# A change to a kernel

A Trainium2 kernel in raw Bass. Each change is traced through the code before it is run; then its result is given, and at the end why.

## The inputs

The reference program's inputs, by name, type and shape:

~~~text
x: float32 [8, 256, 128]
ctx_1024: float32 [8, 64, 128]
mask_BxSxS2_bk0: bool [8, 256, 64]
L0_xattn_ln1_g: float32 [128]
L0_xattn_ln1_b: float32 [128]
L0_xattn_ln2_g: float32 [128]
L0_xattn_ln2_b: float32 [128]
L0_xattn_ln3_g: float32 [128]
L0_xattn_ln3_b: float32 [128]
L0_xattn_a1_wq: float32 [128, 128]
L0_xattn_a1_wk: float32 [128, 128]
L0_xattn_a1_wv: float32 [128, 128]
L0_xattn_a1_wo: float32 [128, 128]
L0_xattn_a1_bo: float32 [128]
L0_xattn_a2_wq: float32 [128, 128]
L0_xattn_a2_wk: float32 [128, 128]
L0_xattn_a2_wv: float32 [128, 128]
L0_xattn_a2_wo: float32 [128, 128]
L0_xattn_a2_bo: float32 [128]
L0_xattn_ff_w1: float32 [128, 1024]
L0_xattn_ff_b1: float32 [1024]
L0_xattn_ff_w2: float32 [512, 128]
L0_xattn_ff_b2: float32 [128]
L0_xattn_d_q1: float32 [1]
L0_xattn_d_k1: float32 [1]
L0_xattn_d_v1: float32 [1]
L0_xattn_d_w1: float32 [1]
L0_xattn_d_q2: float32 [1]
L0_xattn_d_k2: float32 [1]
L0_xattn_d_v2: float32 [1]
L0_xattn_d_w2: float32 [1]
L1_xattn_qn_w: float32 [128]
L1_xattn_qn_b: float32 [128]
L1_xattn_cn_w: float32 [128]
L1_xattn_cn_b: float32 [128]
L1_xattn_n2_w: float32 [128]
L1_xattn_n2_b: float32 [128]
L1_xattn_q_w: float32 [128, 128]
L1_xattn_kv_w: float32 [128, 256]
L1_xattn_proj_w: float32 [128, 128]
L1_xattn_proj_b: float32 [128]
L1_xattn_fc1_w: float32 [128, 512]
L1_xattn_fc1_b: float32 [512]
L1_xattn_fc2_w: float32 [512, 128]
L1_xattn_fc2_b: float32 [128]
L2_xattn_W_qkv: float32 [384, 128]
L2_xattn_b_qkv: float32 [384]
L2_xattn_W_o: float32 [128, 128]
L2_xattn_b_o: float32 [128]
L2_xattn_ln_gamma: float32 [128]
L2_xattn_ln_beta: float32 [128]
L3_xattn_sa_wq: float32 [128, 128]
L3_xattn_sa_bq: float32 [128]
L3_xattn_sa_wk: float32 [128, 128]
L3_xattn_sa_bk: float32 [128]
L3_xattn_sa_wv: float32 [128, 128]
L3_xattn_sa_bv: float32 [128]
L3_xattn_sa_wo: float32 [128, 128]
L3_xattn_sa_bo: float32 [128]
L3_xattn_ca_wq: float32 [128, 128]
L3_xattn_ca_bq: float32 [128]
L3_xattn_ca_wk: float32 [128, 128]
L3_xattn_ca_bk: float32 [128]
L3_xattn_ca_wv: float32 [128, 128]
L3_xattn_ca_bv: float32 [128]
L3_xattn_ca_wo: float32 [128, 128]
L3_xattn_ca_bo: float32 [128]
L3_xattn_ln1_g: float32 [128]
L3_xattn_ln1_b: float32 [128]
L3_xattn_ln2_g: float32 [128]
L3_xattn_ln2_b: float32 [128]
L3_xattn_ln3_g: float32 [128]
L3_xattn_ln3_b: float32 [128]
L3_xattn_router_w: float32 [128, 8]
L3_xattn_router_b: float32 [8]
L3_xattn_e_w1: float32 [8, 128, 512]
L3_xattn_e_b1: float32 [8, 512]
L3_xattn_e_w2: float32 [8, 512, 128]
L3_xattn_e_b2: float32 [8, 128]
~~~

## The kernel

This version passes the check below. Parts that the changes do not touch are left out, as marked.

~~~python
from collections import Counter
from contextlib import ExitStack
import numpy as np
import concourse.bass as bass
from concourse import mybir
F32 = mybir.dt.float32
BF16 = mybir.dt.bfloat16
F16 = mybir.dt.float16
U8 = mybir.dt.uint8
I8 = mybir.dt.int8
ALU = mybir.AluOpType
ACT = mybir.ActivationFunctionType
AX = mybir.AxisListType
P = 128
NBATCH = 8
SEQ = 256
CTX = 64
D = 128
H = 16
# ... lines 20 to 29 left out
WEIGHT_SCALE = 64.0
# ... lines 31 to 33 left out
class Attention:
    def __init__(self, name, over_self, norm="pre", bias=True):
        self.name, self.over_self = name, over_self
# ... lines 37 to 41 left out
        self.units = NBATCH * self.per_batch
        self.steps = 2 * self.per_batch
        self.table, n, m, s = {}, 0, 0, 0
        for p in range(self.first, self.last + 1):
            for t in range(self.steps):
                for j, items in enumerate(self.rounds[t % self.per_batch]):
# ... lines 48 to 57 left out
    def batch(self, p, t, kind):
        return 2 * p + (t - self.delay.get(kind, 0)) // self.per_batch + self.ahead[kind]
# ... lines 60 to 64 left out
    def round(self, p, t, j):
        if t < 0:
            p, t = p - 1, t + self.steps
        if j >= len(self.rounds[t % self.per_batch]):
# ... lines 69 to 74 left out
    def rounds_before(self, p, t):
        if t < 0:
            p, t = p - 1, t + self.steps
        if isinstance(p, int):
            return 1 + self.ordinal(max((at[0] for key, at in self.table.items() if key < (p, t, 0)), default=-1))
        t = next(x for x in range(t, self.steps) if self.rounds[x % self.per_batch])
        return self.round(p, t, 0)[0]
# ... lines 82 to 109 left out
class QuantAttention(Attention):
# ... lines 111 to 114 left out
    def shape(self):
        self.heads = UNIT // self.keys
        self.per_batch = 2 * H // self.heads
# ... lines 118 to 162 left out
    CrossAttention("x2", norm="none"),
    SelfAttention("sa", norm="post"),
    CrossAttention("ca", norm="post"),
    FeedForward("moe", norm="post", experts=EXPERTS),
]
SQUARE = ["a1_q", "a1_k", "a1_v", "a1_o", "a2_q", "a2_k", "a2_v", "a2_o", "x1_v", "x1_o", "x2_v", "x2_o",
          "sa_v", "sa_o", "ca_v", "ca_o"]
STACKED = ["x1", "x2", "sa", "ca"]
EVICTED = {"T": "hT_made", "Q": "q_lo", "QK": "qk_lo", "G": "x_added", "V": "v_made", "K": "ctx_lo", "W": "ctx_valued",
           "C": "chunk_hT"}
COLUMNS = ["a1_g", "a1_b", "a2_g", "a2_b", "f0_g", "f0_b", "x1_g", "x1_b", "f1_g", "f1_b", "sa_g", "sa_b",
           "ca_g", "ca_b", "moe_g", "moe_b", "cn_g", "cn_b"]
ROWS = ["a1_o", "a2_o", "f0_o", "x1_o", "f1_o", "x2_o", "sa_o", "ca_o", "sa_g", "sa_b", "ca_g", "ca_b",
        "moe_g", "moe_b", "out_g", "out_b", "x2_v", "sa_v", "ca_v"]
POST = {"sa": "sa", "ca": "ca", "moe": "moe"}
LOAD_ORDER = ["x", "a", "rows", "x_rest", "b", "c", "ff", "moe"]
EXP1, EXP2 = 3, 18
BIASED = 8
HI_BY_VECTOR = 1
STEPS = ["q1", "k1", "v1", "w1", "q2", "k2", "v2", "w2"]
def counts(layer):
    if isinstance(layer, FeedForward):
        n = NCHUNK * layer.tiles
        c = dict(bn=NBATCH, stats=NBATCH, eps_added=NBATCH, rstd=NBATCH, z=NBATCH, x_based=NBATCH,
                 chunk_turned=NCHUNK, chunk_hT=NCHUNK, up=n, act=n, down=n if layer.experts > 1 else NCHUNK,
                 taken=NCHUNK * layer.experts)
        if layer.norm == "post":
            c["x_scaled"] = NBATCH
        if layer.gated:
            c["gated"] = n
        if layer.experts > 1:
            c.update(hT_part=2 * NCHUNK, u_hi=n // 4, split=n, chain=NCHUNK * layer.chain, routed=NCHUNK * 3, route_exp=NCHUNK * 2, logits=NCHUNK * 3)
        return c
    if isinstance(layer, CrossAttention):
        c = dict(t_done=NBATCH, q_done=NBATCH, g_done=NBATCH, hT_made=NBATCH, q_hi=NBATCH, q_lo=NBATCH, x_added=NBATCH,
                 x_based=NBATCH, scored=2 * layer.HALVES, scored_t=2 * layer.HALVES, context_out=NBATCH,
                 valued=2 * NBATCH, den_ready=NBATCH, context_ready=NBATCH, ctx_done=3, ctx_hi=1, ctx_lo=1,
                 ctx_keyed=1, ctx_keyed_v=1, ctx_valued=2)
        for name in ("maxed", "max_hi", "max_split", "max_turned", "max_landed", "exped"):
            c[name] = layer.HALVES
        if layer.norm != "none":
            for name in ("bn", "stats", "eps_added", "rstd", "z"):
                c[name] = NBATCH
        if layer.norm == "post":
            c["x_scaled"] = NBATCH
        c["shifted"] = NBATCH if layer.norm != "none" else 2
        return c
    if isinstance(layer, SelfAttention):
        n, banks = layer.UNITS, layer.UNITS * layer.banks
        c = dict(scored=banks, maxed=banks, scored_t=banks, exped=banks, max_scaled=n, max_hi=n, max_split=n,
                 max_turned=n, max_landed=n, valued=n, keyed=n, keyed_v=n)
        for name in ("t_done", "qk_done", "v_done", "g_done", "hT_made", "qk_hi", "qk_lo", "v_made", "x_added", "x_based",
                     "bn", "stats", "eps_added", "rstd", "shifted", "z", "x_scaled", "context_out", "den_ready",
                     "context_ready"):
            c[name] = NBATCH
        return c
    n = layer.units
# ... lines 220 to 226 stand in the diff
TOTAL, BASE = Counter(), []
for _layer in LAYERS:
    BASE.append(Counter(TOTAL))
    for _name, _count in counts(_layer).items():
        TOTAL[_name] += _count
SEMAPHORES = list(TOTAL)
def following(index):
    return (LAYERS[index + 1], BASE[index + 1]) if index + 1 < len(LAYERS) else None
A1, A2 = LAYERS[0], LAYERS[1]
JOINED = [(A1, A1.last, 0), (A2, -1, 1), (A1, A1.last, 1), (A2, -1, 2), (A1, A1.last, 2), (A2, -1, 3)]
JOINED += [x for t in range(4) for x in ((A1, A1.last, 3 + t), (A2, 0, t))]
LAST_ROUND = (A1.last, 6)
F0 = LAYERS[2]
TAIL = [(A2, 4, 0), (A2, 4, 1), (F0, 0, None), (A2, 4, 2), (F0, 0, 0), (A2, 4, 3), (F0, 0, 1), (A2, 5, 0), (F0, 0, 2),
        (A2, 5, 1), (F0, 0, 3)]
TURN_BEFORE = (4, 3)
A2.early = sum(key[:2] < (0, 3) for key in A2.table)
A1.late = (A1.table[(*LAST_ROUND, 0)][0], A2.early)
assert A1.late[0] == A1.total[0] - 1
F0, X1, F1, X2, SA, CA, MOE = LAYERS[2:]
def run_of(layer, first, last):
    return [(layer, n) for n in range(first, last + 1)]
def chunk_of(layer, c, *others):
    plan = []
    for k in range(layer.tiles):
        plan += [(layer, (c, k))] + [x for at, x in others if at == k]
    return plan + [(layer, (c, "end"))] + [x for at, x in others if at == "end"]
def context_of(layer):
    return [(layer, (name,)) for name in ("keys", "values0", "values1", "last")]
PLAN = [(F0, (0, "end"))] + chunk_of(F0, 1)
PLAN += chunk_of(F0, 2, *zip((0, 1, 2, 3), [(X1, ("norm",)), (X1, ("normed",))] + context_of(X1)[:2]))
PLAN += chunk_of(F0, 3, *zip((0, 1, 2, 2, 3, 3), context_of(X1)[2:] + run_of(X1, -4, -1)))
PLAN += run_of(X1, 0, 17) + [(F1, (0, "turn"))]
PLAN += chunk_of(F1, 0, (0, (X1, 19)), (2, (X1, 20)))
PLAN.insert(PLAN.index((F1, (0, 0))), (X1, 18))
PLAN += chunk_of(F1, 1, *zip(range(4), context_of(X2))) + chunk_of(F1, 2)
PLAN += chunk_of(F1, 3, *zip((0, 0, 1, 2, 3), run_of(X2, -4, 0)))
PLAN += run_of(X2, 1, 12) + run_of(SA, -9, -7) + run_of(X2, 13, 13) + run_of(SA, -6, -5) + run_of(X2, 14, 14)
PLAN += run_of(SA, -4, -3) + run_of(X2, 15, 16) + run_of(SA, -2, -1)
PLAN += [x for n in range(4) for x in ((X2, 17 + n), (SA, n))] + run_of(SA, 4, 24)
PLAN += [x for n in range(4) for x in ((SA, 25 + n), context_of(CA)[n])]
PLAN += [x for n in range(9) for x in ((CA, n - 4), (SA, 29 + n))] + run_of(CA, 5, 16)
HEAD = [(CA, 17), (MOE, (0, "turn")), (CA, 18), (MOE, (0, "route")), (CA, 19), (MOE, (0, "first")), (CA, 20)]
ROUND, _last = {}, {}
for _layer, _step in PLAN + HEAD:
    for _kind, _x in _layer.rounds_of(_step):
        if 0 <= _x < NBATCH:
            _bank = 0 if _layer is MOE else 1 - max(_last, key=lambda bank: _last[bank][1], default=1)
            ROUND[_layer.name, _kind, _x] = (_bank, _last.get(_bank, (None,))[0])
            _last[_bank] = ((_layer.name, _kind, _x), len(ROUND))
LAST_ON_SECOND = _last[1][0]
def evicted(key):
    name, kind, x = key
    base = BASE[[layer.name for layer in LAYERS].index(name)]
    return EVICTED[kind], base[EVICTED[kind]] + x + 1
def live(index, count=NBATCH):
    return not isinstance(index, int) or 0 <= index < count
def wait(eng, sem, value):
    if not isinstance(value, int) or value > 0:
        eng.wait_ge(sem, value)
# ... lines 287 to 293 left out
    after = following(LAYERS.index(L))
# ... lines 295 to 297 left out
def build(nc, ins, out):
    with ExitStack() as ctx:
# ... lines 300 to 303 left out
        X = sb("X", [P, NBATCH, 2, D])
# ... lines 305 to 312 left out
        score_scale = sb("score_scale", [P, 2])
        neg_scale = sb("neg_scale", [P, 2])
# ... lines 315 to 369 left out
        neg_raw = sb("neg_raw", [P, 4, H])
        neg_max = sb("neg_max", [P, 4, H])
# ... lines 372 to 408 left out
        S = {n: ctx.enter_context(nc.semaphore("s_" + n)) for n in SEMAPHORES}
# ... lines 410 to 453 left out
        LOADS = {
            "x": [(X[:, 0:2, :, :], x_in[:, 0:2])],
            "a": [(cols[:, :], ins["cols"]), (steps[:, :], ins["steps"].partition_broadcast(P)),
                  (ident[:, :], ins["ident"]), (picks[:, :], ins["picks"]),
                  (square[:, 0:squares, :], ins["square"][:, 0:squares])],
            "rows": [(rows[:, :, :].rearrange("p r d -> p (r d)"), ins["rows"].partition_broadcast(P))],
            "x_rest": [(X[:, 2:NBATCH, :, :], x_in[:, 2:NBATCH])],
            "b": [(square[:, squares:, :], ins["square"][:, squares:]), (ctxT[:, :, :, :], ins["ctxT"]),
                  (ctx_rows[:, :, :], ins["ctx_rows"]),
                  (causal_f[:, :, :], ins["causal"]), (mask_u8[:, :, :, :], ins["mask"]),
                  (maskT_u8[:, :, :], ins["maskT"]),
                  (stack_bias[:, :, :, :], ins["stack_bias"])],
            "c": [(plain[:, :, :, :].rearrange("p l w (q k) -> p (l w q) k", q=QUADS),
                   ins["stacked"].rearrange("p l w q k -> p (l w q) k")[:, :, 0:32])],
            "ff": [(ff0_up[:, :], ins["ff0_up"]), (ff0_down[:, :, :], ins["ff0_down"].rearrange("(t p) d -> p t d", p=P)),
                   (ff1_up[:, :], ins["ff1_up"]), (ff1_down[:, :, :], ins["ff1_down"].rearrange("(t p) d -> p t d", p=P)),
                   (ff_bias[:, :], ins["ff_bias"])],
            "moe": [(moe_up[:, :, :], ins["moe_up"].rearrange("e d f -> d e f")),
                    (moe_down[:, :, :, :], ins["moe_down"].rearrange("e (t p) d -> p e t d", p=P)),
                    (router_w[:, :], ins["router_w"]), (router_b[:, :], ins["router_b"].partition_broadcast(P)),
                    (moe_b2[:, :], ins["moe_b2"]), (ranks[:, :, :], ins["ranks"])],
        }
        N_LOADS = {k: 16 * len(v) for k, v in LOADS.items()}
        V_SETUP = 20
        block = ctx.enter_context(nc.Block())
        @block.sync
        def _(sp):
            for name in LOAD_ORDER:
                for dst, src in LOADS[name]:
                    sp.dma_start(dst, src).then_inc(loaded[name], 16)
            index = [L.name for L in LAYERS].index("sa")
            L, B = LAYERS[index], BASE[index]
            for n in range(L.UNITS):
                b, u = n // QUADS, n % QUADS
                src = slice(32 * u, 32 * u + 32)
                if u == 0:
                    sp.wait_ge(S["qk_lo"], B["qk_lo"] + b + 1)
                if n in (0, QUADS):
                    sp.wait_ge(S["scored_t"], B["scored_t"] - (8 if n == 0 else 0))
                if n >= QUADS:
                    sp.wait_ge(S["keyed"], B["keyed"] + n - QUADS + 1)
                    sp.wait_ge(S["keyed_v"], B["keyed_v"] + n - QUADS + 1)
                    sp.wait_ge(stacked[u], STACK * b)
                if n >= 2 * QUADS:
                    sp.wait_ge(S["scored_t"], B["scored_t"] + L.banks * (n - 2 * QUADS + 1))
                for x, part in enumerate((0, 1, 0)):
                    sp.dma_start(KS[32 * x:32 * x + 32, u, :], qk_parts[src, b % 2, 1, part, :]).then_inc(stacked[u], 16)
                for x, part in enumerate((0, 0, 1)):
                    sp.dma_start(QS[32 * x:32 * x + 32, b % 2, u, :], qk_parts[src, b % 2, 0, part, :])\
                      .then_inc(stacked[u], 16)
            out_v = out.rearrange("b (t p) d -> p b t d", p=P)
            with sp.Fori(0, NBATCH // 2) as i:
                for u in range(2):
                    b = 2 * i + u
                    sp.wait_ge(fin["done"], b + 1)
                    sp.dma_start(out_v[:, b, :, :], final[:, u, :, :]).then_inc(fin["stored"], 16)
            sp.wait_ge(fin["stored"], 16 * NBATCH)
        @block.tensor
        def _(pe):
            def quant_scores(L, B, p, t):
                n, u, b = L.steps * p + t, t % L.per_batch, t // L.per_batch % 2
                if not live(n, L.units):
# ... lines 516 to 522 stand in the diff
                tile = P * (u // 4 if L.over_self else u)
                dst = SC[t % 2]
                if L.over_self:
                    group = slice(32 * (u % 4), 32 * (u % 4) + 32)
                    for h in (0, 512):
                        if h:
                            wait(pe, S["exped"], B["exped"] + n - 1)
                        last = pe.matmul(dst[:, h:h + 512], QS[group, b, 0, tile:tile + P], KBD[group, b, h:h + 512],
                                         start=True, stop=True)
                else:
                    for g in range(2):
                        group = slice(64 * g, 64 * g + 64)
                        if g:
                            wait(pe, S["subbed"], B["subbed"] + n - 1)
                        last = pe.matmul(dst[:, 512 * g:512 * g + 512], QS[group, b, 0, tile:tile + P],
                                         KBD[group, b, 0:8 * CTX], start=True, stop=True)
                last.then_inc(S["scored"], 1)
            def quant_turn(L, B, p, t):
                t -= L.lag
                n, ring = L.steps * p + t, t % 4
                if not live(n, L.units):
                    return
                made = "normed" if L.over_self else "rounded"
                wait(pe, S[made], B[made] + n + 1)
                wait(pe, S["landed"], B["landed"] + n - 1)
                dst = TP[t % 2][:, :].bitcast(F16)
                for k in range(8):
                    last = pe.transpose(dst[:, P * k:P * k + P], E16[:, ring, P * k:P * k + P], ident16[:, :])
                last.then_inc(S["turned"], 1)
            def quant_values(L, B, p, t):
                t -= L.lag + 1
                n, u, b = L.steps * p + t, t % L.per_batch, t // L.per_batch % 2
                if not live(n, L.units):
                    return
                wait(pe, S["landed"], B["landed"] + n + 1)
                if u == 0:
                    wait(pe, S["context_out"], B["context_out"] + L.batch(p, t, "M"))
                    if not L.over_self:
                        wait(pe, S["v_cast"], B["v_cast"] + L.batch(p, t, "M") + 1)
                src, at = PT16[:, t % 2, :], P * (u // 4 if L.over_self else u)
                for j in range(2):
                    for g in range(4):
                        c = 256 * g + P * j
                        value = V16[:, b, j, 4 * g + u % 4, :] if L.over_self else VC16[:, b, 2 * g + j, :]
                        last = pe.matmul(CO[32 * g:32 * g + 32, at:at + P], value, src[:, c:c + P],
                                         start=(j == 0 and (u % 4 == 0 or not L.over_self)),
                                         stop=(j == 1 and (u % 4 == 3 or not L.over_self)), skip_group_check=True)
                last.then_inc(S["valued"], 1)
            def query_scores(L, B, n, k):
                if not live(n, L.UNITS):
                    return
                u, b = n % QUADS, n // QUADS
                if k == 0:
                    pe.wait_ge(stacked[u], STACK * (b + 1))
                    pe.wait_ge(S["keyed"], B["keyed"] + n + 1)
                    pe.wait_ge(S["keyed_v"], B["keyed_v"] + n + 1)
                m = L.banks * n + k
                dst = SQ[m % 2]
                wait(pe, S["maxed"], B["maxed"] + max(m - 1, 0))
                keys = KBD[0:96, b % 2, UNIT * u:UNIT * u + UNIT].rearrange("p (g k) -> p g k", g=4)
                i, heads, kn = (0, slice(0, 4), P) if k == 0 else (1, slice(2 * k - 2, 2 * k), SEQ)
                view = dst.rearrange("p (g k) -> p g k", k=kn)
                pe.matmul(view, QS[0:96, b % 2, u, P * i:P * i + P], keys[:, heads, 0:kn], start=True, stop=False,
# ... lines 586 to 597 left out
            def turn_parts(L, B, n, ring):
# ... lines 599 to 602 left out
                for i in range(2):
                    last = pe.transpose(TP[0][:, :].bitcast(BF16)[:, P * i:P * i + P], max_parts[:, ring, i, :],
                                        ident_b[:, :])
                last.then_inc(S["max_turned"], 1)
            def key_scores(L, B, n, k):
# ... lines 608 to 614 left out
                kt, heads, qn = (0, range(2 * k, 2 * k + 2), SEQ) if k < 2 else (1, range(4), P)
                view = SK[m % 2].rearrange("p (g q) -> p g q", q=qn)
                for i, g in enumerate(heads):
# ... lines 618 to 670 left out
            def half_scores(L, B, n):
                if not live(n, L.HALVES):
                    return
                b, a, ring = n // 2, n % 2, n // 2 % 4
# ... lines 675 to 684 left out
                wait(pe, S["maxed"], B["maxed"] + n)
# ... lines 686 to 690 left out
                for i in range(2):
                    for part, (q, k) in enumerate(((0, 0), (0, 1), (1, 0))):
                        for x in range(2):
                            group = slice(32 * (2 * a + x), 32 * (2 * a + x) + 32)
                            last = pe.matmul(SQ[x][:, 256 * i:256 * i + 256], q_parts[group, ring, q, P * i:P * i + P],
# ... lines 696 to 700 left out
            def half_keys(L, B, n):
                if not live(n, L.HALVES):
                    return
                b, a, ring = n // 2, n % 2, n // 2 % 4
# ... lines 705 to 712 left out
                for j in range(2):
                    for part, (q, k) in enumerate(((0, 0), (0, 1), (1, 0))):
                        for x in range(2):
                            group = slice(32 * (2 * a + x), 32 * (2 * a + x) + 32)
                            pe.matmul(SK[x][:, 256 * j:256 * j + 256],
                                      KCTX[group, b, k, 2 * j:2 * j + 2, :].rearrange("p g k -> p (g k)"),
                                      q_parts[group, ring, q, :], start=(not L.masked and j == 0 and part == 0),
# ... lines 720 to 741 left out
            def cross_round(L, B, kind, x):
# ... lines 743 to 746 left out
                if kind == "T":
# ... lines 748 to 751 left out
                    for i in range(2):
                        src = X[:, x, i, :] if L.norm == "none" else z[:, x % 2, i, :]
# ... lines 754 to 807 left out
            def round_of(L, B, p, t, j):
# ... lines 809 to 811 left out
                wait(pe, S["round_free"], B["round_free"] + at[0])
                bank = RD
                items = [x for x in L.rounds[t % L.per_batch][j] if live(L.batch(p, t, x[0][0]))]
# ... lines 815 to 839 left out
            BANK_READERS = ("exped", "maxed", "subbed", "landed", "max_landed", "context_out", "round_free", "act",
                            "hT_made", "q_lo", "qk_lo", "v_made", "x_added", "ctx_lo", "ctx_valued", "gated", "taken", "chunk_hT", "routed")
            def early_chunk(L, c, k):
                B = BASE[LAYERS.index(L)]
                if k is None:
                    pe.wait_ge(S["round_free"], B["round_free"] - 2)
# ... lines 846 to 850 left out
            def quant_step(L, p, t):
# ... lines 852 to 856 left out
                B, n_rounds = BASE[LAYERS.index(L)], len(L.rounds[t % L.per_batch])
# ... lines 858 to 876 left out
            def up(L, B, c, k):
# ... lines 878 to 882 left out
                if L is F1 and c == 0 and k < 2:
                    pe.wait_ge(S["exped" if k else "maxed"], B["exped" if k else "maxed"])
# ... lines 885 to 928 left out
            def experts(L, B):
# ... lines 930 to 977 left out
                    last.then_inc(S["logits"], 1)
                def chunk(c, following):
                    for k in range(L.tiles):
                        if not (isinstance(c, int) and c == 0 and k < 2):
                            up(c, k)
                        if k == 16:
                            turn_combine(c)
                        if k == 22:
                            expert_bias(c)
                        if k == 26 and following:
                            chunk_turn(L, B, c + 1)
                        if k == 30 and following:
                            router(c + 1)
                        if k > 1:
                            down(c, k - 2)
                    down(c, L.tiles - 2)
                    down(c, L.tiles - 1)
                def head(c, k):
                    if k == "turn":
                        pe.wait_ge(loaded["moe"], N_LOADS["moe"])
                        chunk_turn(L, B, c)
                    if k == "route":
                        pe.wait_ge(S["context_out"], B["context_out"])
                        router(c)
                    if k == "first":
                        pe.wait_ge(weights_split, 6 * EXPERTS)
                        pe.wait_ge(S["maxed"], B["maxed"])
                        pe.wait_ge(S["exped"], B["exped"])
                        up(c, 0)
                        up(c, 1)
                for layer, step in HEAD:
                    if layer is L:
                        head(*step)
                    else:
                        plan_step(layer, step)
                chunk(0, True)
                with pe.Fori(1, NCHUNK - 1) as c:
                    chunk(c, True)
                chunk(NCHUNK - 1, False)
            pe.wait_ge(loaded["a"], N_LOADS["a"])
            pe.wait_ge(setup_v, V_SETUP)
            pe.wait_ge(regrouped, 1)
            for i, L in enumerate((A1, A2)):
                if L is A2:
                    pe.wait_ge(loaded["b"], N_LOADS["b"])
                    pe.wait_ge(loaded["ff"], N_LOADS["ff"])
                attention(L, BASE[i])
            for s in BANK_READERS:
                if s != "chunk_hT":
                    wait(pe, S[s], BASE[2][s])
            for L, step in PLAN:
                plan_step(L, step)
            experts(MOE, BASE[-1])
        @block.scalar
        def _(act):
            def quant_exps(L, B, p, t):
                n, ring = L.steps * p + t, t % 4
                if not live(n, L.units):
# ... lines 1036 to 1043 stand in the diff
                                          bias=neg_max[:, ring, h:h + 1], scale=scale,
                                          accum_out=row_sum[:, ring, h:h + 1])
                    if h == (1 if L.over_self else BIASED - 1):
                        last.then_inc(S["exped_half"], 1)
                if not L.over_self:
                    act.wait_ge(S["subbed"], B["subbed"] + n + 1)
                    rest = E[:, ring, CTX * BIASED:]
                    last = act.activation(rest, rest, ACT.Exp, scale=scale)
                last.then_inc(S["exped"], 1)
            def land_halves(L, B, n):
                if not live(n, L.UNITS):
                    return
                act.wait_ge(S["max_turned"], B["max_turned"] + n + 1)
                wait(act, S["scored_t"], B["scored_t"] + L.banks * (n - 2 * QUADS + 1))
                act.activation(QS[96:P, n // QUADS % 2, n % QUADS, :], TP[0][96:P, :].bitcast(F16)[:, 0:SEQ], ACT.Copy)\
                   .then_inc(S["max_landed"], 1)
            def exps(L, B, n, k):
                if not live(n, L.UNITS):
                    return
                m = L.banks * n + k
                act.wait_ge(S["scored_t"], B["scored_t"] + m + 1)
                if k == 0:
                    wait(act, S["valued"], B["valued"] + n - 1)
                act.activation(PT[:, n % 2, 512 * k:512 * k + 512], SK[m % 2], ACT.Exp).then_inc(S["exped"], 1)
            def parts_hi(L, B, x):
                if not live(x):
                    return
                src = bank_of(L, "QK", x)
                act.wait_ge(S["qk_done"], B["qk_done"] + x + 1)
                if x >= 2:
                    for u in range(QUADS):
                        act.wait_ge(stacked[u], STACK * (x - 1))
                for i in range(2):
                    last = act.activation(qk_parts[:, x % 2, i, 0, :], src[:, SEQ * i:SEQ * i + SEQ], ACT.Identity,
                                          bias=plain_bias[:, STACKED.index(L.name), i:i + 1])
                last.then_inc(S["qk_hi"], 1)
            def self_step(L, B, n):
                b, t = n // QUADS, n % QUADS
                if t == 3:
                    cross_take_context(L, B, b - 1)
                exps(L, B, n - 2, 0)
                if t == 0:
                    parts_hi(L, B, b + 1)
                exps(L, B, n - 2, 1)
                if t == 1:
                    take_turned(L, B, b + 2)
                land_halves(L, B, n - 1)
                exps(L, B, n - 2, 2)
                if t == 0:
                    cross_normed(L, B, b + 2)
            def context_hi(L, B):
                act.wait_ge(S["ctx_done"], B["ctx_done"] + 1)
                if L is X1:
                    act.wait_ge(float_v, V_FLOAT)
                if L is CA:
                    for u in range(QUADS):
                        act.wait_ge(stacked[u], STACK * (NBATCH - 1))
                dst, src = ctx_parts[:, 0, :], bank_of(L, "K", 0)[:, :]
                if L.bias:
                    ins_ = act.activation(dst, src, ACT.Identity, bias=plain_bias[:, STACKED.index(L.name), 1:2])
                else:
                    ins_ = act.activation(dst, src, ACT.Copy)
                ins_.then_inc(S["ctx_hi"], 1)
            def make_masks():
                act.wait_ge(loaded["b"], N_LOADS["b"])
                act.activation(maskT_b[:, :, :].rearrange("p b q -> p (b q)"), maskT_u8.rearrange("p b q -> p (b q)"),
                               ACT.Copy, scale=MASKED)
                act.activation(mask_b[:, :, :, :].rearrange("p b t k -> p (b t k)"),
                               mask_u8.rearrange("p b t k -> p (b t k)"), ACT.Copy, scale=MASKED).then_inc(masks_made, 1)
            def queries_hi(L, B, x):
# ... lines 1114 to 1121 left out
                else:
                    ins_ = act.activation(dst, src, ACT.Copy)
                ins_.then_inc(S["q_hi"], 1)
            def take_turned(L, B, x):
# ... lines 1126 to 1129 left out
                if L.norm == "none":
                    ins_ = act.activation(dst, src, ACT.Copy)
                else:
                    ins_ = act.activation(dst, src, ACT.Identity, bias=col(L.name + "_b"), scale=col(L.name + "_g"))
                ins_.then_inc(S["hT_made"], 1)
            def half_land(L, B, n):
# ... lines 1136 to 1139 left out
                act.activation(max_in[:, n % 2, :], TP[0][:, :].bitcast(BF16)[:, 0:SEQ], ACT.Copy)\
# ... lines 1141 to 1149 left out
            def cross_take_context(L, B, x):
# ... lines 1151 to 1154 left out
                act.activation(raw_context[:, x % 2, :], CO[:, :], ACT.Copy).then_inc(S["context_out"], 1)
            def cross_normed(L, B, x):
# ... lines 1157 to 1164 left out
                for i in range(2):
                    last = act.activation(z[:, x % 2, i, :], X[:, y, i, :], ACT.Identity, bias=shift[:, x % 2, i:i + 1],
                                          scale=rstd[:, x % 2, i:i + 1])
# ... lines 1168 to 1180 left out
            def round_off(L, B, p, t):
                n, ring = L.steps * p + t - 2, (t - 2) % 4
# ... lines 1183 to 1186 left out
                act.activation(E16[:, ring, :], E[:, ring, :], ACT.Copy, bias=HALF).then_inc(S["rounded"], 1)
            def quant_take_context(L, B, p, t):
                if (t - L.lag - 1) % L.per_batch:
# ... lines 1190 to 1193 left out
                act.wait_ge(S["valued"], B["valued"] + L.per_batch * (batch + 1))
                scale = out_scale[:, 0:1] if L.name == "a1" else out_scale[:, 1:2]
                act.activation(context[:, b, :], CO[:, 0:SEQ], ACT.Copy, scale=scale).then_inc(S["context_out"], 1)
            def cross_casts(L, B, p, t):
                at = L.round(p, t, 0)
                batch, b = L.batch(p, t, "Q"), L.batch(0, t, "Q") % 2
                if live(batch):
                    act.wait_ge(S["round_free"], B["round_free"] + at[0] + 1)
                    act.activation(QS[:, b, 0, :], q8[:, at[3], 0:SEQ], ACT.Copy).then_inc(S["q_cast"], 1)
                at = L.round(p, t, 1)
                batch, b = L.batch(p, t, "V"), L.batch(0, t, "V") % 2
                if live(batch):
                    act.wait_ge(S["round_free"], B["round_free"] + at[0] + 1)
                    wait(act, S["valued"], B["valued"] + L.per_batch * (batch - 1))
                    src = q8[:, at[3], 0:P].rearrange("p (g m a c) -> p g m a c", g=4, m=2, a=2)
                    for i in range(2):
# ... lines 1210 to 1212 left out
                        last = act.activation(dst, src[rows_, :, :, i, :], ACT.Copy)
                    last.then_inc(S["v_cast"], 1)
            def quant_step(L, p, t):
# ... lines 1216 to 1223 left out
                if not L.over_self and t % L.per_batch == 0:
# ... lines 1225 to 1238 left out
                B = BASE[LAYERS.index(L)]
                if L is SA:
                    self_step(L, B, step)
                elif isinstance(L, CrossAttention):
                    if step == ("keys",):
                        context_hi(L, B)
                    elif not isinstance(step, tuple):
                        cross_step(L, B, step)
                elif L is not MOE and isinstance(step[1], int):
                    activate(L, B, *step)
                    if L is F0 and step == (1, 1):
                        make_masks()
            def experts(L, B):
                banks = (*SQ, *SK)
                for s in ("scored_t", "valued"):
                    act.wait_ge(S[s], B[s])
                def chunk(c):
                    for k in range(L.tiles):
                        n = L.tiles * c + k
                        act.wait_ge(S["up"], B["up"] + n + 1)
                        wait(act, S["down"], B["down"] + n - 3)
                        bias = ff_bias[:, 12 + k:13 + k]
                        last = act.activation(U_full[:, k % 4, :], banks[k % 4], ACT.Gelu, bias=bias,
                                              scale=1 / WEIGHT_SCALE)
                        if k % 4 != HI_BY_VECTOR:
                            last = act.activation(U_parts[:, k % 4, 0, :], banks[k % 4], ACT.Gelu, bias=bias,
                                                  scale=1 / WEIGHT_SCALE)
                        last.then_inc(S["act"], 1)
                chunk(0)
                with act.Fori(1, NCHUNK) as c:
                    chunk(c)
            act.wait_ge(setup_v, V_SETUP)
            for i, L in enumerate((A1, A2)):
                if L is A2:
                    act.wait_ge(loaded["ff"], N_LOADS["ff"])
                attention(L, BASE[i])
            for L, step in PLAN + HEAD:
                plan_step(L, step)
            experts(MOE, BASE[-1])
        @block.vector
        def _(dve):
            def norm_stats(B, batch, b, name="bn", name2="stats", sems=S):
                for i in range(2):
                    last = dve.bn_stats(bn[:, b, i, :], X[:, batch, i, :])
                last.then_inc(sems[name], 1)
                wait_apart(dve, sems[name], B[name] + batch + 1, dve_order)
                for i in range(2):
                    last = dve.bn_aggr(mv[:, b, i, :], bn[:, b, i, :])
                last.then_inc(sems[name2], 1)
            def norm_apply(B, batch, b, sems=S, z=z):
                wait(dve, sems["rstd"], B["rstd"] + batch + 1)
                for i in range(2):
                    last = dve.tensor_scalar(z[:, b, i, :], X[:, batch, i, :], mv[:, b, i, 0:1], rstd[:, b, i:i + 1],
                                             ALU.subtract, ALU.mult)
                last.then_inc(sems["z"], 1)
            def quant_maxima(L, B, p, t):
                n, ring = L.steps * p + t, t % 4
                if not live(n, L.units):
# ... lines 1297 to 1308 stand in the diff
                                      ALU.subtract).then_inc(S["subbed"], 1)
            def maxima(L, B, n, k):
                if not live(n, L.UNITS):
                    return
                m, ring = L.banks * n + k, n % 2
                if k == 0:
                    wait(dve, S["max_split"], B["max_split"] + n - 1)
                dve.wait_ge(S["scored"], B["scored"] + m + 1)
                if k == 0:
                    dst, src = neg_quad[:, ring, 0, :], SQ[m % 2].rearrange("p (h k) -> p h k", k=P)
                else:
                    dst, src = neg_quad[:, ring, 1, 2 * k - 2:2 * k], SQ[m % 2].rearrange("p (h k) -> p h k", k=SEQ)
                dve.tensor_reduce(dst, src, AX.X, ALU.max, negate=True).then_inc(S["maxed"], 1)
            def invert_sums(L, B, p, t):
                n, pair, ring = L.steps * p + t - 2, L.steps // 2 * p + (t - 2) // 2, slice((t - 2) % 4, (t - 2) % 4 + 2)
                if t % 2 or not live(n, L.units):
                    return
                dve.wait_ge(S["exped"], B["exped"] + n + 2)
                sums = row_sum[:, ring, 0:L.heads]
                if not L.over_self:
                    dve.tensor_reduce(row_sum[:, ring, BIASED:], E[:, ring, CTX * BIASED:].rearrange(
                        "p r (h k) -> p r h k", k=CTX), AX.X, ALU.add).then_inc(S["row_summed"], 1)
                    dve.wait_ge(S["row_summed"], B["row_summed"] + pair + 1)
                i = STEPS.index("w1" if L.name == "a1" else "w2")
                dve.tensor_scalar(row_sum_w[:, ring, 0:L.heads], sums, steps[:, i:i + 1], None, ALU.mult)\
                   .then_inc(S["raw_sum"], 1)
                dve.wait_ge(S["raw_sum"], B["raw_sum"] + pair + 1)
                dve.reciprocal(inv_sum[:, ring, 0:L.heads], row_sum_w[:, ring, 0:L.heads]).then_inc(S["summed"], 1)
            def quant_land(L, B, p, t):
                t -= L.lag
                n, ring = L.steps * p + t, t % 2
                if not live(n, L.units):
                    return
                wait(dve, S["valued"], B["valued"] + n - 1)
                dve.wait_ge(S["turned"], B["turned"] + n + 1)
                dve.tensor_scalar(PT16[:, ring, :], TP[t % 2][:, :].bitcast(F16), HALF + QMAX, -HALF, ALU.min,
                                  ALU.add).then_inc(S["landed"], 1)
            def round_of(L, B, p, t, j):
                at = L.round(p, t, j)
                if at is None:
                    return
                r, m, s, h = at
                bank = RD
                items = [x for x in L.rounds[t % L.per_batch][j] if live(L.batch(p, t, x[0][0]))]
                done = [0]
                def part(ins):
                    done[0] += 1
                    ins.then_inc(S["part"], 1)
                    dve.wait_ge(S["part"], B["part"] + m + done[0])
                dve.wait_ge(S["round_done"], B["round_done"] + r + 1)
                if items[0][0] == "Q0":
                    int_items(L, B, bank, items, p, t, h, m).then_inc(S["round_free"], 1)
                    return
                for kind, c in items:
                    b, batch = L.batch(0, t, kind[0]) % 2, L.batch(p, t, kind[0])
                    if kind == "T":
                        dst, src = hT[:, b, :], bank[:, c:c + SEQ]
                        last = dve.tensor_scalar(dst, src, col(L.name + "_g"), col(L.name + "_b"), ALU.mult, ALU.add)
                    elif kind == "G":
                        dve.wait_ge(S["x_based"], B["x_based"] + batch + 1)
                        x = X[:, batch, :, :]
                        last = dve.tensor_tensor(x, bank[:, c:c + SEQ].rearrange("p (t d) -> p t d", t=2), x, ALU.add)
                    else:
                        if not L.over_self:
                            wait(dve, S["q_cast"], B["q_cast"] + min(batch + 2, NBATCH))
                        else:
                            wait(dve, S["valued"], B["valued"] + L.per_batch * (batch - 1))
                        last = value_item(L, bank, c, b, h, part)
                last.then_inc(S["round_free"], 1)
            def int_items(L, B, bank, items, p, t, h, m):
                for kind, c in items if L.over_self else items[::-1]:
                    i = STEPS.index(kind[0].lower() + L.name[1])
                    nk = SEQ if kind == "Q0" or L.over_self else CTX
                    if kind == "K0":
                        wait(dve, S["keyed"], B["keyed"] + L.batch(p, t, "K"))
# ... lines 1384 to 1477 left out
            def half_max(L, B, n):
# ... lines 1479 to 1482 left out
                dve.tensor_reduce(neg_half[:, n % 2, :, :, :].rearrange("p x i g -> p (x i g)"),
                                  SC[0][:, :].rearrange("p (h k) -> p h k", k=CTX), AX.X, ALU.max, negate=True)\
                    .then_inc(S["maxed"], 1)
# ... lines 1486 to 1497 left out
            def add_to_x(L, B, x):
# ... lines 1499 to 1503 left out
                dve.tensor_tensor(X[:, x, :, :], src, X[:, x, :, :], ALU.add).then_inc(S["x_added"], 1)
# ... lines 1505 to 1592 left out
            def quant_step(L, p, t):
# ... lines 1594 to 1596 left out
                i, o = LAYERS.index(L), t % L.per_batch
# ... lines 1598 to 1609 left out
                for j in range(len(L.rounds[t % L.per_batch])):
# ... lines 1611 to 1630 left out
            def chunk_of_x(c):
                batches = slice(2 * c, 2 * c + 2) if isinstance(c, int) else bass.ds(2 * c, 2)
                return X[:, batches, :, :].rearrange("p b t d -> p (b t d)")
# ... lines 1634 to 1648 left out
            def experts(L, B):
# ... lines 1650 to 1715 left out
                def routing(c, part):
# ... lines 1717 to 1726 left out
                    if part == 0:
# ... lines 1728 to 1730 left out
                        link(TR(route_s[:, 0, :], v(0), AX.X, ALU.max))
                        link(TT(v(1), v(0), wide(0), ALU.subtract))
                        assert done[0] == EXP1
                    if part == 1:
                        dve.wait_ge(S["route_exp"], 2 * c + 1)
                        link(TR(route_s[:, 1, :], v(2), AX.X, ALU.add))
                        link(dve.reciprocal(route_s[:, 2, :], route_s[:, 1, :]))
                        link(TT(v(3), v(2), wide(2), ALU.mult))
                        link(TR(route_s[:, 3, :], v(3), AX.X, ALU.max))
                    if part == 2:
                        link(TT(v(4), v(3), wide(3), ALU.is_equal))
                        link(TT(v(5), v(4), ranks[:, :, :], ALU.mult))
                        link(TR(route_s[:, 7, :], v(5), AX.X, ALU.max))
                        link(TT(v(8), ranks[:, :, :], wide(7), ALU.is_equal))
                    if part == 3:
                        link(dve.scalar_tensor_tensor(v(7), v(8), -2.0, v(3), ALU.mult, ALU.add))
                        link(TR(route_s[:, 6, :], v(7), AX.X, ALU.max))
                        link(TT(v(4), v(7), wide(6), ALU.is_equal))
                    if part == 4:
                        link(TT(v(5), v(4), ranks[:, :, :], ALU.mult))
                        link(TR(route_s[:, 7, :], v(5), AX.X, ALU.max))
# ... lines 1752 to 1791 left out
            def setup():
# ... lines 1793 to 1811 left out
                link(dve.tensor_tensor(score_scale[:, :], pair[:, :, 0], pair[:, :, 1], ALU.mult))
                link(dve.tensor_scalar(neg_scale[:, :], score_scale[:, :], -SCALE, None, ALU.mult))
                link(dve.tensor_scalar(score_scale[:, :], score_scale[:, :], SCALE, None, ALU.mult))
# ... lines 1815 to 1819 left out
            def setup_float(part):
# ... lines 1821 to 1830 left out
                if part == 1:
                    link(dve.tensor_copy(causal_b[:, :, :], causal_f[:, :, :]))
                    link(dve.tensor_reduce(key_pair[:, :], ident[:, 96:P].rearrange("p (g r) -> p r g", g=QUADS)[:, 0:2, :],
                                           AX.X, ALU.add))
# ... lines 1835 to 1838 left out
                    link(dve.tensor_reduce(part_rows[:, :], ident[:, :].rearrange("p (q r) -> p r q", q=QUADS)[:, 0:8, :],
                                           AX.X, ALU.add))
# ... lines 1841 to 1870 left out
            wait(dve, S["round_free"], BASE[2]["round_free"])
# ... lines 1872 to 1875 left out
        def _(pool):
# ... lines 1877 to 1881 left out
            def base(L, B, batch, b):
                wait_apart(pool, S["z"], B["z"] + batch + 1, pool_order)
                x = X[:, batch, :, :]
# ... lines 1885 to 1893 left out
            def split_halves(L, B, n):
                if not live(n, L.UNITS):
                    return
                pool.wait_ge(S["maxed"], B["maxed"] + L.banks * (n + 1))
# ... lines 1898 to 1906 left out
            def quad_keys(L, B, n):
# ... lines 1908 to 1916 left out
                last.then_inc(S["keyed"], 1)
# ... lines 1918 to 1925 left out
            def normalise(L, B, p, t):
                n, pair, ring = L.steps * p + t - 2, L.steps // 2 * p + (t - 2) // 2, (t - 2) % 4
# ... lines 1928 to 1930 left out
                if L.over_self:
                    if live(n - 4, L.units):
                        wait_apart(pool, S["turned"], B["turned"] + n - 3, pool_order)
                    for h in range(L.heads):
                        last = pool.tensor_scalar(E16[:, ring, SEQ * h:SEQ * h + SEQ], E[:, ring, SEQ * h:SEQ * h + SEQ],
                                                  inv_sum[:, ring, h:h + 1], HALF, ALU.mult, ALU.add)
                else:
                    e = E[:, ring, :].rearrange("p (h k) -> p h k", h=H)
                    last = pool.tensor_tensor(e, e, inv_sum[:, ring, :, None].to_broadcast([P, H, CTX]), ALU.mult)
                last.then_inc(S["normed"], 1)
            def keys(L, B, p, t):
                if t % L.per_batch:
# ... lines 1943 to 1952 left out
                last.then_inc(S["keyed"], 1)
# ... lines 1954 to 1959 left out
            def half_split(L, B, n):
                if not live(n, L.HALVES):
                    return
                pool.wait_ge(S["maxed"], B["maxed"] + n + 1)
# ... lines 1964 to 1980 left out
            def cross_base(L, B, x):
                if L.norm == "none" and live(x):
                    pool.wait_ge(S["t_done"], B["t_done"] + x + 1)
                    pool.tensor_tensor(X[:, x, :, :], X[:, x, :, :], row(L.name + "_o")[:, None, :].to_broadcast([P, 2, D]),
# ... lines 1985 to 2002 left out
            def quant_step(L, p, t):
                if L is F0:
                    return
                i, o = LAYERS.index(L), t % L.per_batch
# ... lines 2007 to 2104 left out
            def regroup():
                pool.wait_ge(loaded["a"], N_LOADS["a"])
                for i, name in enumerate(("a1_q", "a1_k")):
                    heads = w(name).rearrange("p (i g d) -> p g i d", i=4, g=4)
                    last = pool.tensor_copy(by_unit[:, i, :].rearrange("p (g i d) -> p g i d", g=4, i=4), heads)
# ... lines 2110 to 2190 left out
~~~

## The check

Each version is built for the chip and then run in the instruction-level simulator with its race detector on. The run must end, and the outputs must be finite and agree with the reference within bounds. A version can fail by a data race, a semaphore race, a deadlock, NaN or inf, wrong values, a read of memory that it has not written, or a refusal by the build. The simulator fills memory that was never written with NaN and refuses most reads of bytes that still belong to an earlier tile.

## Change 1, to the kernel above

~~~diff
--- before.py
+++ after.py
@@ -220,7 +220,8 @@
     c = dict(round_done=layer.total[0], round_free=layer.total[0], part=layer.total[1],
              bn=NBATCH, stats=NBATCH, eps_added=NBATCH, rstd=NBATCH, z=NBATCH, x_based=NBATCH, context_out=NBATCH)
     c.update(scored=n, maxed=n, exped=n, raw_sum=n // 2, summed=n // 2, normed=n, turned=n, landed=n, valued=n,
-             keyed=NBATCH, raw_max=n, exped_half=n)
+             keyed=NBATCH, exped_half=n)
+    c["scaled_max" if layer.over_self else "raw_max"] = n
     if not layer.over_self:
         c.update(subbed=n, row_summed=n // 2, rounded=n, q_cast=NBATCH, v_cast=NBATCH)
     return c
@@ -516,7 +517,7 @@
                     return
                 wait(pe, S["exped_half"], B["exped_half"] + n - 1)
                 if u == 0:
-                    wait(pe, S["round_free"], B["round_free"] + L.rounds_before(p, t))
+                    wait(pe, S["round_free"], B["round_free"] + L.rounds_before(p, t - L.per_batch + 1))
                     wait(pe, S["keyed"], B["keyed"] + L.batch(p, t, "M") + 1)
                     if not L.over_self:
                         wait(pe, S["q_cast"], B["q_cast"] + L.batch(p, t, "M") + 1)
@@ -1036,8 +1037,13 @@
                     return
                 scale = score_scale[:, 0:1] if L.name == "a1" else score_scale[:, 1:2]
                 act.wait_ge(S["maxed"], B["maxed"] + n + 1)
+                if L.over_self:
+                    act.activation(neg_max[:, ring, 0:L.heads], neg_raw[:, ring, 0:L.heads], ACT.Copy, scale=score_scale[:, 0:1])\
+                       .then_inc(S["scaled_max"], 1)
                 used = "normed" if L.over_self else "rounded"
                 wait(act, S[used], B[used] + n - 3)
+                if L.over_self:
+                    act.wait_ge(S["scaled_max"], B["scaled_max"] + n + 1)
                 for h in range(L.heads if L.over_self else BIASED):
                     head = slice(L.keys * h, L.keys * h + L.keys)
                     last = act.activation(E[:, ring, head], SC[t % 2][:, head], ACT.Exp,
@@ -1297,12 +1303,14 @@
                     return
                 src = SC[t % 2][:, :].rearrange("p (h k) -> p h k", k=L.keys)
                 dve.wait_ge(S["scored"], B["scored"] + n + 1)
-                dve.tensor_reduce(neg_raw[:, ring, 0:L.heads], src, AX.X, ALU.max).then_inc(S["raw_max"], 1)
-                dve.wait_ge(S["raw_max"], B["raw_max"] + n + 1)
-                biased, layer = (L.heads, 0) if L.over_self else (BIASED, 1)
-                dve.tensor_scalar(neg_max[:, ring, 0:biased], neg_raw[:, ring, 0:biased],
-                                  neg_scale[:, layer:layer + 1], None, ALU.mult).then_inc(S["maxed"], 1)
-                if not L.over_self:
+                if L.over_self:
+                    dve.tensor_reduce(neg_raw[:, ring, 0:L.heads], src, AX.X, ALU.max, negate=True)\
+                       .then_inc(S["maxed"], 1)
+                else:
+                    dve.tensor_reduce(neg_raw[:, ring, 0:L.heads], src, AX.X, ALU.max).then_inc(S["raw_max"], 1)
+                    dve.wait_ge(S["raw_max"], B["raw_max"] + n + 1)
+                    dve.tensor_scalar(neg_max[:, ring, 0:BIASED], neg_raw[:, ring, 0:BIASED], neg_scale[:, 1:2], None,
+                                      ALU.mult).then_inc(S["maxed"], 1)
                     wait(dve, S["rounded"], B["rounded"] + n - 3)
                     dve.tensor_tensor(E[:, ring, CTX * BIASED:].rearrange("p (h k) -> p h k", k=CTX), src[:, BIASED:, :],
                                       neg_raw[:, ring, BIASED:, None].to_broadcast([P, H - BIASED, CTX]),
~~~

### Trace

1. The hunks in diff order.
 - `counts`: `raw_max=n` leaves the common dict. `scaled_max` is counted for the over-self layer, `raw_max` for the other.
 - `quant_scores`: the `round_free` wait at `u == 0` goes from `rounds_before(p, t)` to `rounds_before(p, t - L.per_batch + 1)`. Buffers behind it: QS, KBD, perhaps V16.
 - `quant_exps`: for over-self, ScalarE makes `neg_max` from `neg_raw` with scale `score_scale[:, 0:1]`, increments `scaled_max`, and later waits on it.
 - `quant_maxima`: over-self has one `tensor_reduce(..., negate=True)` into `neg_raw`, which increments `maxed`. The other layer keeps reduce, wait and multiply.

2. Counts. With 256 keys and a 1024-wide SC, A1 has 4 heads, `per_batch` 8, `steps` 16, 64 units. A2 has 64 keys, 16 heads, `per_batch` 2, `steps` 4, 16 units. `BASE` entries are Counters, so `B["scaled_max"]` in A1 is 0, and `B["raw_max"]` in A2 is now 0 because A1 adds none. DVE's A2 wait is `B["raw_max"] + n + 1`: 1 at n=0, 16 at n=15, each after one increment. In A1 `scaled_max` runs 1, 2, … 64, one increment per unit. Each name has one incrementing engine. One more semaphore name is small against the 256 on the core, of which some are reserved. Counts agree.

3. Values. Setup multiplies the pair product by `-SCALE` into `neg_scale` and by `SCALE` into `score_scale`. Old: max × neg_scale. New: (−max) × score_scale. These are the same number. Is column 0 right for every over-self layer? `quant_exps` picks column 0 for "a1", the old DVE code picked column 0 for over-self, and the kept branch uses column 1. The column matches.

4. Legality and first writer. `neg_raw` and `neg_max` are `sb` tiles, `[P, 4, H]`. `ACT.Copy` with a `[P,1]` scale already stands in `quant_take_context` (`scale=out_scale[:, 0:1]`); the Trainium skill on ScalarE describes the scale as an immediate or a per-partition pointer. Who writes `neg_raw[:, ring, 0:4]` first? The DVE reduce, whose completion increments `maxed`; ScalarE waits `maxed >= n+1` before the copy. `score_scale` is written in setup, and ScalarE waits `setup_v` before either attention. All bytes read are written.

5. Is `neg_max` read stale by the exps on the same engine? Copy, then `wait_ge(S["scaled_max"], n+1)`, then the exps with `bias=neg_max[:, ring, h:h+1]`. The wait names the copy's own completion, so the read-after-write is ordered.

6. Does DVE overwrite `neg_raw[ring]` before ScalarE has read unit n−4? Take n=4, ring 0. The reduce waits `scored >= 5`; PE's score for n=4 waits `exped_half >= 3`, so unit 2 has done heads 0 and 1. That exp follows ScalarE's `scaled_max` wait for unit 2, hence the copies of units 0 to 2. Unit 0 is read. At n=63 the value is 62, giving unit 61, while unit 59 is the old owner of ring 3. The same chain, with the second half's `exped >= n-1`, shows unit n−4's exps ended before `maxed` lets the copy overwrite `neg_max`.

7. Change of layer. A2 unit 0 uses ring 0, last owned by A1 unit 60. A2's score waits `exped_half >= 64 + 0 - 1 = 63`, so A1 unit 62 is past its copy and half its exps, and unit 60 is finished in order before it. A2 n=3, ring 3: the wait is 66, past A1 unit 63. DVE's writes of `neg_raw` and `neg_max` in A2 therefore follow ScalarE's uses in A1. At A1's own start no earlier user is printed.

8. PSUM. Could ScalarE's exp meet DVE's reduce in one SC bank? In A1 the only DVE read of SC for the unit is the reduce, and `maxed` rides on it. The dropped `tensor_scalar` read only SBUF. PE's next writes still need `exped_half` and `exped`. No new overlap arises.

9. The weaker wait: is QS for batch M complete? For A1 at t=8 the new bound is rounds before (p,1), which still includes (p,0); at t=0 it is before (p−1,9), which includes (p−1,8). Thus the first step of the previous batch is kept. `cross_casts` takes Q from `round(p, t, 0)` at `t % per_batch == 0`, the step kept. For A2, `q_cast` orders the QS write anyway. For A1 the table of rounds is left out. Suppose its Q0 came later in the batch: int_items casts Q0 and K0 of one round, Q0 first, and PE still waits `keyed >= M+1`, but the copy into QS comes after both casts, so that wait would not cover it. That pool step consumes K, though its own wait is left out.

10. KBD stays covered by `keyed`. What of V16, which in A1 has no wait of its own in `quant_values`? The old bound took in V rounds of steps t−7 to t−1; the new one does not. Yet `quant_values` waits `landed >= n+1`, incremented by DVE's `quant_land`, at step t+lag. DVE writes V16 itself in `value_item`, at rounds of earlier steps, so earlier on that queue; the Trainium skill calls VectorE's queue strict FIFO, and its DRAIN note has the next op start after the pipe empties. The same page warns that DRAIN does not make an adjacent same-engine read-after-write safe, but here the reader is PE, behind a semaphore on a later DVE op that itself waited on `turned`. PE's later rounds also wait `round_free >= B + at[0]`, all earlier rounds. V16 looks held.

11. Does `rounds_before` build? Negative t: A1 t=−7 becomes (p−1, 9), A2 t=−1 becomes (p−1, 3). With symbolic p, `next(...)` must find a nonempty round in 9..15: `LAST_ROUND = (A1.last, 6)` shows rounds at index 6, so x=14 at the latest. With a symbolic p, A2 would need `rounds[1]` nonempty; that list is left out, and nothing printed shows it empty. Integer p has `default=-1`, a bound of no rounds. A smaller bound cannot add a deadlock.

12. Hang from the new order? ScalarE needs `maxed` before the copy and `normed >= n-3` after it; `normed` of older units depends on older `exped`, not on this unit. No cycle forms.

13. Weighing: the riskiest accesses are PE's reads of QS and V16 under the weaker wait. QS is held by the kept first-step rounds, V16 by `landed`. The scaled maximum is held by `scaled_max` and `exped_half`. The residual doubt is the omitted round tables. The forecast is a pass.

Verdict before the run: it passes the check (chance of passing: 83 in 100).

### Result

The version passed the check. It also gave the right result on a Trainium2 chip.

## Why change 1 passed

A near version deadlocked:

~~~text
DeadlockException: Deadlock detected!
simulate(): machine quiescent with 32 timeline(s) still parked — deadlock:
  core 0 I-11521: parked on SemWait { wait: SyncWait { sync_type: semaphore, id: 120, ant_name: Some("s_raw_max"), wait_mode: sem_ge_imm, wait_value: Some(65), wait_reg: None }, receive_overhead_ns: 7 }
  core 0 I-14626: parked on SemWait { wait: SyncWait { sync_type: semaphore, id: 102, ant_name: Some("s_part"), wait_mode: sem_ge_imm, wait_value: Some(26), wait_reg: None }, receive_overhead_ns: 35 }
[cut]
~~~

From that version to this one:

~~~diff
--- before.py
+++ after.py
@@ -221,7 +221,6 @@
              bn=NBATCH, stats=NBATCH, eps_added=NBATCH, rstd=NBATCH, z=NBATCH, x_based=NBATCH, context_out=NBATCH)
     c.update(scored=n, maxed=n, exped=n, raw_sum=n // 2, summed=n // 2, normed=n, turned=n, landed=n, valued=n,
-             keyed=NBATCH, raw_max=n, exped_half=n)
-    if layer.over_self:
-        c["scaled_max"] = n
+             keyed=NBATCH, exped_half=n)
+    c["scaled_max" if layer.over_self else "raw_max"] = n
     if not layer.over_self:
         c.update(subbed=n, row_summed=n // 2, rounded=n, q_cast=NBATCH, v_cast=NBATCH)
~~~

The likeliest place to break was the semaphore base carried from the first attention layer into the second. After the change, DVE increments `raw_max` only in the branch that is not over-self, yet its wait there is `dve.wait_ge(S["raw_max"], B["raw_max"] + n + 1)`, and `B` sums `counts` of all earlier layers. The line that keeps it right is `c["scaled_max" if layer.over_self else "raw_max"] = n`: A1 adds 0 to `raw_max`, so A2 waits for 1 at n=0 and 16 at n=15, each met by the reduce just before it.

The near version left `raw_max=n` in the common dict. A1 then counted 64 increments that no instruction makes, so A2's first wait was for 64 + 0 + 1 = 65. The message shows exactly that: `s_raw_max`, `wait_value: Some(65)`. Only one increment precedes the wait, and A2's 16 could never reach 65. The other parked wait that is shown, on `s_part`, is likely a consequence; the message reports 32 parked timelines and is cut.

The rule comes from the code: the table must count precisely the increments a layer issues. On the new data path, `scaled_max` orders the copy before the exps, and `exped_half` holds the reuse of `neg_raw`.

The trace in hindsight. The forecast was right. Step 2 decided it: "`B["raw_max"]` in A2 is now 0 because A1 adds none", with waits from 1 to 16. The 64 units it gives for A1 are confirmed by the near version's 65.

Steps 6 and 7 recount correctly: 3 for n=4, 62 for n=63, then 63 and 66 in A2.

Steps 9 and 10 rest on left-out lines: where A1's Q round falls, the wait inside `keys`, and `value_item`. Step 11 leaves open whether A2's `rounds[1]` is nonempty. The pass settles that the kernel builds and that the weaker `round_free` wait raised no fault in this run; the chip run gave the right result.

To carry over. When a change moves a semaphore's increments into one layer type, recount every layer's entry in the table from which later layers' wait bases are summed: a count with no matching increment raises every later layer's waits on that semaphore, here beyond what the increments can reach.
